# A change to a kernel

A Trainium2 kernel in raw Bass. Each change is traced through the code before it is run; then its result is given, and at the end why.

## The inputs

From the reference program:

~~~python
kernel_name = 'mk_hybrid_d1_jaxref_r8_9dc3aa'
~~~

The reference program's inputs, by name, type and shape:

~~~text
L0_attn_a_x: float32 [4, 512, 128]
L0_attn_a_W_q: float32 [64, 128]
L0_attn_a_W_k: float32 [64, 128]
L0_attn_a_W_v: float32 [1024, 128]
L0_attn_a_W_nudge: float32 [16, 4, 4]
L0_attn_a_chamber_bonus: float32 [16, 16]
L0_attn_a_W_out: float32 [128, 1024]
L0_attn_a_simple_roots: float32 [4, 4]
L0_attn_b_Wq: float32 [128, 128]
L0_attn_b_Wk: float32 [128, 128]
L0_attn_b_Wv: float32 [128, 128]
L0_attn_b_Wo: float32 [128, 128]
L0_attn_b_gn_w: float32 [128]
L0_attn_b_gn_b: float32 [128]
L0_ffn_router_DE: float32 [128, 8]
L0_ffn_w_in_shared_FD: float32 [256, 128]
L0_ffn_w_out_shared_DF: float32 [128, 256]
L0_ffn_w_swiglu_FD: float32 [256, 128]
L0_ffn_w_in_eDF: float32 [8, 128, 256]
L0_ffn_w_swiglu_eDF: float32 [8, 128, 256]
L0_ffn_w_out_eFD: float32 [8, 256, 128]
~~~

## The kernel

This version passes the check below. Parts that the changes do not touch are left out, as marked.

~~~python
import numpy as np
import concourse.bass as bass
from concourse import mybir
from contextlib import ExitStack
def hybrid_block_kernel(nc: bass.Bass, x_in: bass.AP, w_qk: bass.AP, w_qk_rows: bass.AP, fold: bass.AP,
                        w_v: bass.AP, bonus: bass.AP, w_out: bass.AP, ret_qkv: bass.AP, ret_o: bass.AP,
                        gn: bass.AP, router: bass.AP, ffn_in: bass.AP, ffn_out: bass.AP,
                        consts: bass.AP, out: bass.AP):
    F32 = mybir.dt.float32
    BF16 = mybir.dt.bfloat16
    I32 = mybir.dt.int32
    ALU = mybir.AluOpType
    ACT = mybir.ActivationFunctionType
    AX = mybir.AxisListType
    P = 128
    B, T, D = x_in.shape
    TT = T // P
    NT = B * TT
    H = 16
# ... lines 20 to 23 left out
    J = TT * H
    DK = 4
# ... lines 26 to 28 left out
    E = router.shape[1]
    U = E + 1
    FF = ffn_in.shape[1] // (2 * U)
    EPS = 1e-5
# ... lines 33 to 38 left out
    NS = -(-((2 * NT * P + E * (P - 1)) // P) // NB) * NB
# ... lines 40 to 42 left out
    with ctx:
        def sb(name, shape, dt=F32):
            return ctx.enter_context(nc.sbuf_tensor(name, shape, dt))
        def sem(name):
            return ctx.enter_context(nc.semaphore(name))
        x = sb("x", [P, NT, D])
        cst = sb("cst", [P, consts.shape[1]])
        ident = cst[:, 0:128]
        causal = cst[:, 128:256]
        groupavg = cst[:, 256:384]
        statemask = cst[:, 384:512]
        qkdecay = cst[:, 512:768]
        order = cst[:, 768:776]
        decay128 = cst[:, 832:833]
        keyheads = cst[:, 833:837]
        tileno = cst[:, 837:837 + NS]
        queryheads = cst[:, 837 + NS:841 + NS]
# ... lines 60 to 64 left out
        rqkv = sb("rqkv", [P, 3 * D])
        rwo = sb("rwo", [P, D])
        gnw = sb("gnw", [P, 2])
        wproj = sb("wproj", [P, 4 * H * DK])
        wrows = sb("wrows", [H * DK, 2 * D])
        wfold = sb("wfold", [H * DK, 2 * H * DK])
        wv = sb("wv", [P, H * DV])
        wo = sb("wo", [P, 2 * NG, D])
        slots = sb("slots", [P, 2 * NT], I32)
        expert = sb("expert", [P, NS], I32)
        ints = sb("ints", [P, E], I32)
        ones = sb("ones", [P, P])
        zrow = sb("zrow", [P, D + 2])
        homes = sb("homes", [P, 2 * NT + NS], I32)
        home = sb("home", [P, NB], I32)
# ... lines 80 to 82 left out
        nv = sb("nv", [P, 3 * J])
        ny = sb("ny", [P, 3 * J])
        nt = sb("nt", [P, 3 * J])
        xn = sb("xn", [P, TT, D])
        xnT = sb("xnT", [P, T])
# ... lines 88 to 93 left out
        qt = sb("qt", [P, T], BF16)
        kt = sb("kt", [P, T], BF16)
        o = sb("o", [P, TT, HG * DV])
        ot = sb("ot", [P, 2, T])
# ... lines 98 to 114 left out
        bT = take(T)
        mT = take(T)
# ... lines 117 to 123 left out
        btab = sb("btab", [P, H, 16])
        blo = sb("blo", [P, J, 8])
        bdf = sb("bdf", [P, J, 8])
        qpart = sb("qpart", [P, 3, J * DK], BF16)
        kpart = sb("kpart", [P, 3, J * DK], BF16)
        mpart = sb("mpart", [P, 3, J], BF16)
        bpart = sb("bpart", [P, 3, J], BF16)
        bank = [ctx.enter_context(nc.psum_tensor(f"bank{i}", [P, 512], F32)) for i in range(8)]
        names = """
            x_loaded x_rest loads loads_v loads_late consts_ready zero_set zeroed finished stored phase seen
            fold_ready proj_ready xn_ready xn_turned xnT_ready qk_done qk_out qk_used v_done v_out
            dots_ready tanh_ready sig_used bonus_ready bonus_turned max_ready max_turned max_used
            k_cleared k_parts k_placed
# ... lines 137 to 144 stand in the diff
        fetched = [sem(f"fetched{b}") for b in range(B)]
        block = ctx.enter_context(nc.Block())
        def projected(eng):
            eng.drain().then_inc(S["phase"], 1)
            eng.wait_ge(S["phase"], 4)
        QB, KB, AVB, SB = bank[6], bank[7], bank[4:6], bank[0:4]
        BLK = [0, 512, 1024, 896]
        CHUNKS = [((0, 0),), ((1, 0), (3, 384)), ((2, 0),)]
        WIDTH = [512, 512, 256]
        TINY = 1e-38
        ve = nc.vector
        def rsqrt(v, y, t):
            ve.tensor_scalar(y.bitcast(I32), v.bitcast(I32), 1, None, ALU.logical_shift_right)
            ve.drain()
            ve.tensor_scalar(y.bitcast(I32), y.bitcast(I32), -1.0, float(0x5f3759df), ALU.mult, ALU.add)
            ve.drain()
            for _ in range(3):
                ve.tensor_tensor(t, y, y, ALU.mult)
                ve.drain()
                ve.scalar_tensor_tensor(t, t, -0.5, v, ALU.mult, ALU.mult)
                ve.drain()
                ve.scalar_tensor_tensor(y, t, 1.5, y, ALU.add, ALU.mult)
                ve.drain()
        def layernorm_stats(tiles):
# ... lines 169 to 175 left out
            inverse_deviations(slice(tiles[0], tiles[-1] + 1))
        def inverse_deviations(own):
            ve.tensor_scalar(nv[:, own], mv[:, own, 1], EPS, None, ALU.add)
            ve.drain()
            rsqrt(nv[:, own], lninv[:, own], nt[:, own])
        def normalise(b, outs, at=None):
            for t in range(TT):
                j = bass.ds(b * TT + t, 1)
                k = j if at is None else bass.ds(at + t, 1)
                last = ve.tensor_scalar(outs(t), x[:, j, :].rearrange("p a d -> p (a d)"),
                                        mv[:, k, 0:1].rearrange("p a d -> p (a d)"), lninv[:, k],
                                        ALU.subtract, ALU.mult)
            return last
        def normalise_early(b, part, rows):
            if part == 0:
                for t in range(TT):
                    ve.bn_stats(st6[:, t, :], x[:, bass.ds(b * TT + t, 1), :].rearrange("p a d -> p (a d)"))
                ve.drain()
                for t in range(TT):
                    ve.bn_aggr(mv[:, t, :], st6[:, t, :])
                ve.drain()
            elif part == 1:
                inverse_deviations(slice(0, TT))
                ve.drain()
            elif part == 2:
                normalise(b, lambda t: rows[:, 0, bass.ds(b * TT + t, 1), 0:D].rearrange("p a d -> p (a d)"),
                          at=0).then_inc(S["x_static"], 1)
        late_room = qks[:, :, :].rearrange("p s n -> p (s n)").bitcast(F32)
        rows_of = [v.rearrange("p (k t w) -> p k t w", k=2, t=NT)
                   for v in (big[:, 0:2 * NT * RW], late_room[:, STEPS * TT * P - 2 * NT * RW:STEPS * TT * P])]
        assert NT * RW <= NG * TT * HG * VW
        def proj_pe(pe):
            te = nc.tensor
            def project(b):
                pe.wait_ge(S["xn_ready"], b + 1)
                pe.sem_inc(S["seen"], 1)
                for t in range(TT):
                    last = te.transpose(bank[0][:, t * P:(t + 1) * P], xn[:, t, :], ident)
# ... lines 214 to 216 left out
                for t in range(TT):
                    last = te.matmul(bank[1 + t // 2][:, (t % 2) * 256:(t % 2) * 256 + 256],
                                     xnT[:, t * P:(t + 1) * P], wproj[:, :], start=True, stop=True)
# ... lines 220 to 222 left out
                for n in range(2 * TT):
                    pe.wait_ge(S["v_out"], b * 2 * TT + n + 1)
                    te.matmul(bank[3 + n % 2][:, :], xnT[:, (n // 2) * P:(n // 2 + 1) * P],
                              wv[:, (n % 2) * 512:(n % 2 + 1) * 512], start=True, stop=True)\
                        .then_inc(S["v_done"], 1)
            def turn_max(b):
                pe.wait_ge(S["max_ready"], b + 1)
                pe.wait_ge(S["max_used"], b + 1)
                pe.sem_inc(S["seen"], 1)
                for t in range(TT):
                    last = te.transpose(bank[6][:, t * H:(t + 1) * H], mT[0:H, t * P:(t + 1) * P],
                                        ident[0:H, 0:H])
                last.then_inc(S["max_turned"], 1)
            def turn_bonus(b):
                pe.wait_ge(S["bonus_ready"], b + 1)
                pe.sem_inc(S["seen"], 1)
                for t in range(TT):
                    last = te.transpose(bank[5][0:H, t * P:(t + 1) * P],
                                        bont[:, t * H:(t + 1) * H], ident)
# ... lines 242 to 244 left out
            te.matmul(bank[0][:, 0:64], wrows[:, 0:D], wfold[:, 0:64], start=True, stop=True)
            te.matmul(bank[0][:, 64:128], wrows[:, D:2 * D], wfold[:, 64:128], start=True, stop=True)\
                .then_inc(S["fold_ready"], 1)
            pe.wait_ge(S["proj_ready"], 1)
            pe.sem_inc(S["xn_turned"], 1)
# ... lines 250 to 259 left out
        def proj_act(act):
            se = nc.scalar
            act.wait_ge(S["fold_ready"], 1)
            se.activation(wproj[:, 128:256], bank[0][:, 0:128], ACT.Copy).then_inc(S["proj_ready"], 1)
            act.sem_inc(S["qk_out"], 1)
            act.sem_inc(S["v_out"], 2)
# ... lines 266 to 270 left out
            def copy_x(b):
                act.wait_ge(S["xn_turned"], b + 2)
                se.activation(xnT[:, :], bank[0][:, :], ACT.Copy).then_inc(S["xnT_ready"], 1)
            def copies(b):
                act.wait_ge(S["qk_done"], b + 1)
                act.wait_ge(S["qk_used"], b + 1)
                for half in range(2):
                    src = bank[1 + half][:, :].rearrange("p (t k g c) -> p t (k g) c", t=2, k=4, g=NG)
                    dst = qk.rearrange("p k (g t r) d -> p t (k g) (r d)", g=NG, t=TT)
                    dsq = sq.rearrange("p (k g t c) -> p t (k g) c", k=3, g=NG, t=TT)
                    for t in range(2):
                        se.activation(dsq[:, 2 * half + t], src[:, t, 0:3 * NG], ACT.Square)
                        last = se.activation(dst[:, 2 * half + t], src[:, t], ACT.Copy)
                last.then_inc(S["qk_out"], 1)
            def values(b, half):
                for n in range(half * TT, (half + 1) * TT):
                    act.wait_ge(S["v_done"], b * 2 * TT + n + 1)
                    for g in range(2):
                        last = se.activation(V[:, b, 2 * (n % 2) + g, n // 2, :, 0:DV],
                                             bank[3 + n % 2][:, g * 256:(g + 1) * 256]
                                             .rearrange("p (r w) -> p r w", r=HG), ACT.Copy)
                    last.then_inc(S["v_out"], 1)
            act.sem_inc(S["sig_used"], 1)
            act.wait_ge(S["k_cleared"], 1)
            def batch(b, final=False):
                copies(b)
                values(b, 0)
                values(b, 1)
                if not final:
                    copy_x(b + 1)
                tanh(b)
                act.wait_ge(S["k_parts"], b + 1)
                for slots_, i in (((0, 12, 20), 0), ((4, 16), 1), ((8,), 2)):
                    d = ks[:, bass.ds(b * NG, NG), :].rearrange("p g (q s) -> p (g q) s", s=SLOT)
                    for c in slots_:
                        last = se.activation(d[:, :, c:c + DK],
                                             kpart[:, i, :].rearrange("p (j w) -> p j w", w=DK), ACT.Copy)
                last.then_inc(S["k_placed"], 1)
# ... lines 309 to 329 left out
        def proj_pool(pool):
            ge = nc.gpsimd
# ... lines 332 to 339 left out
            ge.tensor_copy(homes[:, :], rowno).then_inc(S["zero_set"], 1)
# ... lines 341 to 348 left out
            with pool.Fori(0, B) as b:
                pool.wait_ge(S["tanh_ready"], b + 1)
                pool.sem_inc(S["seen"], 1)
# ... lines 352 to 366 left out
                pool.sem_inc(S["sig_used"], 1)
                pool.wait_ge(S["bonus_turned"], b + 1)
                pool.sem_inc(S["seen"], 1)
# ... lines 370 to 375 left out
        def proj_dve(dve):
            ve.memset(qs.rearrange("p s n -> p (s n)"), 0.0)
            dve.wait_ge(S["x_loaded"], 2 * 16)
            ve.tensor_copy(identb[:, :], ident).then_inc(S["consts_ready"], 1)
            layernorm_stats(range(TT))
            dve.sem_inc(S["qk_used"], 1)
            dve.sem_inc(S["k_placed"], 1)
            dve.sem_inc(S["max_used"], 1)
            dve.sem_inc(S["bonus_turned"], 1)
            def scale(b):
                dve.wait_ge(S["xn_turned"], b + 1)
                dve.sem_inc(S["seen"], 1)
                normalise(b, lambda t: xn[:, t, :]).then_inc(S["xn_ready"], 1)
# ... lines 389 to 392 left out
            def main(b, first=False):
# ... lines 394 to 403 left out
                ve.tensor_tensor(by4(dots), qk[:, 3], wide(rk), ALU.mult).then_inc(S["dots_ready"], 1)
# ... lines 405 to 411 left out
                dve.sem_inc(S["seen"], 1)
                split(ve, kv, kpart, res)
                dve.sem_inc(S["k_parts"], 1)
# ... lines 415 to 419 left out
            def scan(b):
                dve.wait_ge(S["bonus_turned"], b + 2)
                dve.sem_inc(S["seen"], 1)
# ... lines 423 to 427 left out
            def place_max(b):
                dve.wait_ge(S["max_turned"], b + 1)
                ve.tensor_scalar(mneg.rearrange("p (g t r) -> p t g r", g=NG, t=TT),
                                 bank[6][:, 0:J].rearrange("p (t g r) -> p t g r", t=TT, g=NG),
                                 -1.0, None, ALU.mult).then_inc(S["max_used"], 1)
# ... lines 433 to 459 left out
        def turn(te, s, to, src):
# ... lines 461 to 463 left out
            last.then_inc(S["turned"], 1)
# ... lines 465 to 472 left out
        def average(pe, te, s, g, tiles=range(TT)):
# ... lines 474 to 530 left out
        def attn_act(act):
            se = nc.scalar
            act.sem_inc(S["expd"], 4)
# ... lines 534 to 551 left out
        def attn_pool(pool):
            ge = nc.gpsimd
            def mask(s, g):
                for c, at, n in ((0, BLK[0], 1), (1, BLK[1], 2), (2, BLK[2], 1)):
                    pool.wait_ge(S["expd"], 12 * s + 3 * g + c + 5)
                    pool.sem_inc(S["seen"], 1)
# ... lines 558 to 560 left out
                    last = ge.affine_select(out=blk, in_=blk, compare_op=ALU.is_ge, fill=0.0, base=0,
                                            pattern=[[0, n], [1, P]] if n > 1 else [[1, P]],
                                            channel_multiplier=-1)
# ... lines 564 to 567 left out
        def attn_dve(dve):
            dve.sem_inc(S["normed"], 2)
            dve.sem_inc(S["added"], 1)
            def norm(s, g, first=False):
# ... lines 572 to 577 left out
                ve.tensor_tensor(o[:, :, g * DV:(g + 1) * DV], sums[:, :, 0:DV],
                                 rec[:, :].rearrange("p (t w) -> p t w", w=1).to_broadcast([P, TT, DV]),
                                 ALU.mult).then_inc(S["normed"], 1)
                ve.drain()
            def add(s):
# ... lines 583 to 587 left out
            def operands(s, c):
                dve.wait_ge(S["turned"], 2 * s + c + 1)
# ... lines 590 to 621 left out
        def room2(n):
            late[0] += n
            assert late[0] <= STEPS * TT * HG * VW
            return big[:, late[0] - n:late[0]]
# ... lines 626 to 651 left out
        def route_dve(dve, f):
# ... lines 653 to 676 left out
            ve.tensor_tensor(pick[2][:, :, :], pick[0][:, :, :], pick[1][:, :, :], ALU.add).then_inc(S["picked"], 1)
# ... lines 678 to 731 left out
        def route_pe(pe, f):
# ... lines 733 to 751 left out
            te.matmul(bank[4][:, 0:NT * E], causal, either, start=True, stop=True).then_inc(S["counted"], 1)
        def route_act(act, f):
            se = nc.scalar
            rows = rows_of[f]
            for b in range(B):
# ... lines 757 to 759 left out
                se.activation(xT2[b % 2], bank[b % 2][:, :], ACT.Copy).then_inc(S["x_copied"], 1)
# ... lines 761 to 763 left out
            se.activation(gts[:, :, :], top[:, :, :], ACT.Tanh, scale=0.5).then_inc(S["gated"], 1)
        def scatter_pool(pool, f):
            pool.wait_ge(S["routed"], f + 1)
            pool.wait_ge(S["zeroed"], 4 * 16)
            for t in range(NT):
                for k in range(2):
                    c = k * NT + t
                    nc.gpsimd.indirect_dma_start(xg[f][:, :], bass.IndirectOffsetOnAxis(slots[:, c:c + 1], 0),
                                                 rows_of[f][:, k, t, :], None).then_inc(S["scattered"], 16)
        def results_pool(pool, f):
            base = f * (NT + NS) + NT
            with pool.Fori(0, NS // NB) as i:
                for k in range(NB):
                    pool.wait_ge(S["y_copied"], base + i * NB + k + 2)
                    pool.wait_ge(S["homed"], f * NS + i * NB + k + 1)
                    pool.sem_inc(S["seen"], 1)
                    nc.gpsimd.indirect_dma_start(yg[f][:, :], bass.IndirectOffsetOnAxis(home[:, k:k + 1], 0),
                                                 ys[:, k, :], None).then_inc(stored_y[k], 16)
        def fetch_dve(dve, f, b):
            dve.wait_ge(fetched[b], 16 * 2 * (f + 1))
            for k in range(2):
                last = ve.tensor_tensor(x[:, b * TT:(b + 1) * TT, :], x[:, b * TT:(b + 1) * TT, :],
                                        back[:, b * TT:(b + 1) * TT, k, :], ALU.add)
                if k == 0:
                    ve.drain()
            return last
# ... lines 790 to 802 left out
        def units_sp(sp, f):
            for base, turns, shared in units_of(f):
# ... lines 805 to 808 left out
                with sp.Fori(0, turns) as i:
                    for k in range(NB):
                        j = i * NB + k
                        sp.wait_ge(S["u_copied"], base + j + 1)
# ... lines 813 to 822 left out
        def units_pe(pe, f):
# ... lines 824 to 826 left out
            for base, turns, shared in units_of(f):
# ... lines 828 to 834 left out
                def turn_x(i, k):
                    pe.wait_ge(loaded[k], 16 * (base // NB + i + 1))
                    pe.wait_ge(S["u_copied"], base + i * NB + k + NB - 1)
                    te.transpose(XTB[k % 2][:, 0:P], xs[:, k, 0:D], ident).then_inc(S["u_turned"], 1)
                def mid(i, k, w):
                    pe.wait_ge(S["u_copied"], base + i * NB + k + 1 + NB)
                    pe.wait_ge(S["hidden"], base + i * NB + k + 1)
                    te.matmul(MID[k][:, :], xT[:, k, :], wff[:, w, :], start=True, stop=True)\
                        .then_inc(S["mids"], 1)
                def turn_h(i, k):
                    pe.wait_ge(S["hidden"], base + i * NB + k + 1 + NB)
                    pe.wait_ge(S["h_copied"], base + i * NB + k + 1)
                    for c in range(2):
                        last = te.transpose(HTB[:, c * P:(c + 1) * P], hid[:, k, c * P:(c + 1) * P], ident)
                    last.then_inc(S["h_turned"], 1)
                def down(i, k, w):
                    pe.wait_ge(S["h_copied"], base + i * NB + k + 2)
                    pe.wait_ge(S["y_copied"], base + i * NB + k + 1)
# ... lines 853 to 856 left out
                def slot(i, k, first, final):
                    if k < NB - 1:
                        turn_x(i, k + 1)
                    elif not final:
                        turn_x(i + 1, 0)
                    mid(i, k, whose[k])
                    if not first or k >= 2:
                        turn_h(*ago(i, k, 2))
                    if not first or k >= 3:
# ... lines 866 to 868 left out
                    elif not final:
# ... lines 870 to 879 left out
        def units_act(act, f):
            se = nc.scalar
            if f == 0:
                act.sem_inc(S["h_copied"], 1)
            for base, turns, shared in units_of(f):
                def copy_h(i, k):
                    act.wait_ge(S["h_turned"], base + i * NB + k + 1)
                    se.activation(hT[:, k, :], HTB[:, 0:FF], ACT.Copy).then_inc(S["h_copied"], 1)
                def slot(i, k, first, final):
                    act.wait_ge(S["mids"], base + i * NB + k + 1)
                    se.activation(tan[:, k, :], MID[k][:, 0:FF], ACT.Tanh, scale=0.5 if shared else gate[:, k, 0:1])\
                        .then_inc(S["tanhs"], 1)
                    if not first or k >= 2:
                        copy_h(*ago(i, k, 2))
                    if not shared and (not first or k >= 3):
                        result(*ago(i, k, 3))
                def result(i, k):
                    if not (f == 0 and isinstance(i, int) and i == 0):
                        act.wait_ge(stored_y[k], 16 * (f * NS // NB + i))
                    act.wait_ge(S["downs"], base + i * NB + k + 1)
                    se.activation(ys[:, k, :], OUTB[:, 0:D], ACT.Copy).then_inc(S["y_copied"], 1)
# ... lines 901 to 908 left out
        def units_dve(dve, f):
            if f == 0:
                dve.sem_inc(S["hidden"], NB)
                dve.sem_inc(S["y_copied"], 1)
                dve.sem_inc(S["u_copied"], NB)
            for base, turns, shared in units_of(f):
                def copy_x(i, k):
                    dve.wait_ge(S["u_turned"], base + i * NB + k + 1)
                    ve.tensor_copy(gate[:, k, 0:2], xs[:, k, D:D + 2])
                    if not shared:
                        ve.tensor_copy(gate[:, k, 2:3].bitcast(I32), xs[:, k, D + 2:RW].bitcast(I32))
                    ve.tensor_copy(xT[:, k, :], XTB[k % 2][:, 0:P]).then_inc(S["u_copied"], 1)
                def hide(i, k):
                    dve.wait_ge(S["tanhs"], base + i * NB + k + 1)
                    ve.scalar_tensor_tensor(tan[:, k, :], tan[:, k, :], 1.0, MID[k][:, 0:FF], ALU.add, ALU.mult)
                    ve.drain()
                    ve.scalar_tensor_tensor(hid[:, k, :], tan[:, k, :], 0.5 if shared else gate[:, k, 1:2],
                                            MID[k][:, FF:2 * FF], ALU.mult, ALU.mult).then_inc(S["hidden"], 1)
                def result(i, k):
                    dve.wait_ge(S["downs"], base + i * NB + k + 1)
                    xj = x[:, i * NB + k, :]
                    ve.tensor_tensor(xj, xj, OUTB[:, 0:D], ALU.add).then_inc(S["y_copied"], 1)
                def keep_home(i, k):
                    if not (f == 0 and isinstance(i, int) and i == 0):
                        dve.wait_ge(stored_y[k], 16 * (f * NS // NB + i))
                    ve.tensor_copy(home[:, k:k + 1], gate[:, k, 2:3].bitcast(I32)).then_inc(S["homed"], 1)
                def slot(i, k, first, final):
                    if k < NB - 1:
                        copy_x(i, k + 1)
                    elif not final:
                        copy_x(i + 1, 0)
                    if not shared and (not first or k >= 2):
                        keep_home(*ago(i, k, 2))
                    if not first or k >= 1:
                        hide(*ago(i, k, 1))
                    if shared and (not first or k >= 3):
                        result(*ago(i, k, 3))
                copy_x(0, 0)
                unit_loop(dve, turns, slot)
                hide(turns - 1, NB - 1)
                if not shared:
                    keep_home(turns - 1, NB - 2)
                    keep_home(turns - 1, NB - 1)
                for k in range(NB - 3, NB):
                    if shared:
# ... lines 954 to 998 stand in the diff
                ve.tensor_tensor(state, STB[:, 0:D], statemask, ALU.mult).then_inc(S["r_state"], 1)
# ... lines 1000 to 1005 stand in the diff
        def r_norm_dve(dve, b, n, part):
            if part == 0:
                dve.wait_ge(S["r_ycopied"], b + 1)
                ve.bn_stats(st6[:, NT, :], y)
                ve.drain()
                ve.bn_aggr(st[:, 8:10], st6[:, NT, :]).then_inc(S["r_stats"], 1)
                ve.drain()
            elif part == 1:
                dve.wait_ge(S["r_avg"], 2 * b + 1)
                ve.tensor_copy(st[:, 2:4], YB[n][:, 0:2])
                ve.drain()
                ve.tensor_tensor(dev, st[:, 8:9], mu, ALU.subtract)
                ve.drain()
                ve.tensor_tensor(dev, dev, dev, ALU.mult).then_inc(S["r_stats"], 1)
                ve.drain()
            elif part == 2:
# ... lines 1022 to 1031 stand in the diff
                ve.tensor_scalar(zT, y, aa, bb, ALU.mult, ALU.add).then_inc(S["r_z"], 1)
        def r_add_dve(dve, b, n):
            dve.wait_ge(S["r_out"], b + 1)
            xb = x[:, bass.ds(b * TT, TT), :]
            ve.tensor_tensor(xb, xb, YB[n][:, :].rearrange("p (t d) -> p t d", t=TT), ALU.add)\
                .then_inc(S["r_added"], 1)
        assert B == 4
        def retain_loop(eng, batch):
            batch(0, 0, True, False)
            with eng.Fori(0, (B - 2) // RS) as i:
                for n in (1, 0):
# ... lines 1043 to 1087 stand in the diff
                if part_ != 1:
                    normalise_early(B - 2, (0, None, 1, 2)[part_], rows_of[1])
            r_add_dve(dve, B - 1, (B - 1) % RS)
# ... lines 1091 to 1156 stand in the diff
            te.matmul(YB[n][:, at], groupavg, src, start=True, stop=True).then_inc(S["r_avg"], 1)
        def r_out_pe(pe, te, b, n):
            pe.wait_ge(S["r_z"], b + 1)
            for t in range(TT):
                last = te.matmul(YB[n][:, t * P:(t + 1) * P], zT[:, t * P:(t + 1) * P], rwo[:, :],
                                 start=True, stop=True)
            last.then_inc(S["r_out"], 1)
        def retain_pe(pe):
            te = nc.tensor
            def batch(b, n, first, final):
                o_ = 1 - n
# ... lines 1168 to 1240 stand in the diff
            x_src = x_in.rearrange("b (t p) d -> p b t d", p=P)
            for dst, src in ((x[:, 0:TT, :], x_src[:, 0]), (cst[:], consts)):
                sp.dma_start(dst, src).then_inc(S["x_loaded"], 16)
            early = ((wproj[:, 0:2 * H * DK], w_qk), (wrows[:], w_qk_rows), (wfold[:], fold),
                     (btab[:], bonus.partition_broadcast(P)), (wv[:], w_v))
            for dst, src in early[0:3]:
                sp.dma_start(dst, src).then_inc(S["loads"], 16)
            for b in range(1, B):
                sp.dma_start(x[:, b * TT:(b + 1) * TT, :], x_src[:, b]).then_inc(S["x_rest"], 16)
            for dst, src in early[3:]:
                sp.dma_start(dst, src).then_inc(S["loads_v"], 16)
            late = ((wo[:], w_out), (wr[:], router), (wff[:], ffn_in), (wfo[:], ffn_out),
                    (rqkv[:], ret_qkv), (rwo[:], ret_o), (gnw[:], gn))
# ... lines 1254 to 1256 left out
            for f in range(2):
# ... lines 1258 to 1261 left out
                with nc.allow_non_contiguous_dma(reason="a word of each slot's row"):
                    sp.dma_start(slot_rows[:, :, D + 2:RW].bitcast(I32),
# ... lines 1264 to 1273 left out
        def _(pe):
# ... lines 1275 to 1283 left out
        def _(act):
# ... lines 1285 to 1293 left out
        def _(pool):
# ... lines 1295 to 1303 left out
        def _(dve):
# ... lines 1305 to 1312 left out
            for b in range(B):
                fetch_dve(dve, 1, b).then_inc(S["finished"], 1)
def host_layout(i):
    H, DK, D, P, E = 16, 4, 128, 128, 8
    NT = i["L0_attn_a_x"].size // D // P
    NS = -(-((2 * NT * P + E * (P - 1)) // P) // 4) * 4
# ... lines 1319 to 1322 left out
    a["w_qk"] = np.concatenate([wq.T, wk.T], 1)
    a["w_qk_rows"] = np.concatenate([wq, wk], 1)
    fold = np.zeros((H * DK, 2 * H * DK), np.float32)
    for h in range(H):
        s = slice(h * DK, (h + 1) * DK)
        fold[s, s] = f("L0_attn_a_W_nudge")[h]
        fold[s, slice(H * DK + h * DK, H * DK + (h + 1) * DK)] = f("L0_attn_a_simple_roots").T
    a["fold"] = fold
    a["w_v"] = f("L0_attn_a_W_v").T
    a["bonus"] = f("L0_attn_a_chamber_bonus")
    a["w_out"] = f("L0_attn_a_W_out").T.reshape(8, P, D).transpose(1, 0, 2)
    a["ret_qkv"] = np.concatenate([f(f"L0_attn_b_W{n}").T for n in "qkv"], 1)
    a["ret_o"] = f("L0_attn_b_Wo").T
# ... lines 1336 to 1338 left out
    pairs.append(np.concatenate([f("L0_ffn_w_in_shared_FD").T, f("L0_ffn_w_swiglu_FD").T], 1))
    a["ffn_in"] = np.concatenate(pairs, 1)
    outs = [f("L0_ffn_w_out_eFD")[e] for e in range(E)] + [f("L0_ffn_w_out_shared_DF").T]
    a["ffn_out"] = np.concatenate([w.reshape(2, P, D).transpose(1, 0, 2).reshape(P, 2 * D) for w in outs], 1)
    gam = 1.0 - 2.0 ** (-5.0 - np.arange(H) * (8.0 / H))
    ch = np.repeat(gam, D // H)
    tok = np.arange(P)[:, None]
# ... lines 1346 to 1367 left out
~~~

## The check

Each version is built for the chip and then run in the instruction-level simulator with its race detector on. The run must end, and the outputs must be finite and agree with the reference within bounds. A version can fail by a data race, a semaphore race, a deadlock, NaN or inf, wrong values, a read of memory that it has not written, or a refusal by the build. The simulator fills memory that was never written with NaN and refuses most reads of bytes that still belong to an earlier tile. The race detector takes semaphore waits and drains, with what follows from them, as order. Queue order serves between TensorE's matmuls and transposes, except in the row-tile case below; on another engine it does not order a compute instruction's write after an earlier compute instruction's read, whatever the distance. It also counts as data races, when nothing orders them, two engines on one PSUM bank and 32-partition quadrant, reads included; two matmuls from different row tiles of one tiling mode into one bank and quadrant; and two Pool instructions in which different Q7 cores both read or both write the same 16 partitions, the cores being counted from each operand's start partition. A wait on an engine's compute instruction covers its earlier compute instructions. Most reads of SBUF or PSUM bytes last written under another tensor's name are refused, padding included.

## Change 1, to the kernel above

~~~diff
--- before.py
+++ after.py
@@ -137,8 +137,8 @@
             turned operands scored expd masked averaged normed o_turned o_copied outed added
             x_static x_turned x_copied x_kept f_scored picked counted gated mapped routed scattered
             u_turned u_copied mids tanhs hidden h_turned h_copied downs y_copied homed
-            r_zeroed r_xn r_turned r_xT r_qk r_v r_vspread r_decayed r_opT r_op r_opq r_scored r_masked
-            r_kv r_state r_summed r_ycopied r_stats r_avg r_var r_affine r_z r_out r_added"""
+            r_zeroed r_xn r_turned r_tables r_xT r_proj r_vspread r_decayed r_op r_scored r_masked r_copied r_selected
+            r_kv r_state r_applied r_summed r_ycopied r_stats r_avg r_var r_affine r_z r_out r_added"""
         S = {n: sem(n) for n in names.split()}
         loaded = [sem(f"loaded{k}") for k in range(4)]
         stored_y = [sem(f"stored_y{k}") for k in range(4)]
@@ -954,45 +954,40 @@
                         result(turns - 1, k)
         late[0] = 0
         RS = 2
-        qk_d = room2(RS * TT * 2 * D).rearrange("p (n t c) -> p n t c", n=RS, t=TT)
+        k_d = room2(RS * T).rearrange("p (n t c) -> p n t c", n=RS, t=TT)
+        v_tok = room2(RS * T).rearrange("p (n t c) -> p n t c", n=RS, t=TT)
         qT = room2(RS * T).rearrange("p (n c) -> p n c", n=RS)
-        qR = room2(RS * 4 * T).rearrange("p (n t r c) -> p n t r c", n=RS, t=TT, r=4)
-        kT = room2(RS * 4 * T).rearrange("p (n m c) -> p n m c", n=RS, m=4)
-        sT = room2(2 * H * P).rearrange("p (n m r q) -> p n m r q", n=2, m=4, r=4)
+        kT = room2(RS * T).rearrange("p (n c) -> p n c", n=RS)
+        qm = room2(RS * 4 * T).rearrange("p (n t m c) -> p n t m c", n=RS, t=TT, m=4)
+        sT = room2(2 * H * P).rearrange("p (n r m q) -> p n r m q", n=2, r=4, m=4)
         state = room2(D)
         stmp = room2(D)
+        decT = room2(2 * P).rearrange("p (k c) -> p k c", k=2)
+        half = room2(1)
         vm = room[:, 0:RS * TT * 4 * D].rearrange("p (n t m c) -> p n t m c", n=RS, t=TT, m=4)
         y = room[:, RS * TT * 4 * D:RS * TT * 4 * D + T]
         zT = room[:, RS * TT * 4 * D + T:RS * TT * 4 * D + 2 * T]
         st = sb("st", [P, 16])
-        SCB, YB, STB, QKB, VB = (bank[1], bank[2]), (bank[0], bank[7]), bank[5], (bank[4], bank[6]), bank[3]
-        def newton(e, v, y_, t):
-            e.tensor_scalar(y_.bitcast(I32), y_.bitcast(I32), -1.0, float(0x5f3759df), ALU.mult, ALU.add)
-            e.drain()
-            for _ in range(3):
-                e.tensor_tensor(t, y_, y_, ALU.mult)
-                e.drain()
-                e.tensor_tensor(t, t, v, ALU.mult)
-                e.drain()
-                e.tensor_scalar(t, t, -0.5, 1.5, ALU.mult, ALU.add)
-                e.drain()
-                e.tensor_tensor(y_, t, y_, ALU.mult)
-                e.drain()
+        SCB, YB, STB, PRB = (bank[1], bank[2], bank[5], bank[6]), (bank[0], bank[7]), bank[4], bank[3]
+        BY_DVE, BY_ACT = (0, 1), (2, 3)
         mu, avar, dev, msq, aa, bb = (st[:, i:i + 1] for i in range(2, 8))
         def r_scale_dve(dve, b):
             normalise(b, lambda t: xn[:, t, :]).then_inc(S["r_xn"], 1)
-        def r_decay_dve(dve, b, n, c):
-            dve.wait_ge(S["r_qk"], 2 * b + c + 1)
-            ve.tensor_tensor(qk_d[:, n, 2 * c:2 * c + 2, :],
-                             QKB[c][:, :].rearrange("p (t c) -> p t c", t=2),
-                             qkdecay.rearrange("p (t c) -> p t c", t=1).to_broadcast([P, 2, 2 * D]),
+        def r_decay_dve(dve, b, n, part):
+            dve.wait_ge(S["r_proj"], 4 * b + part + 1)
+            to, table = ((qT[:, n, :].rearrange("p (t c) -> p t c", t=TT), decT[:, 0, :]),
+                         (kT[:, n, :].rearrange("p (t c) -> p t c", t=TT), decT[:, 1, :]),
+                         (k_d[:, n, :, :], qkdecay[:, D:2 * D]))[part]
+            ve.tensor_tensor(to, PRB[:, :].rearrange("p (t c) -> p t c", t=TT),
+                             table.rearrange("p (t c) -> p t c", t=1).to_broadcast([P, TT, D]),
                              ALU.mult).then_inc(S["r_decayed"], 1)
-        def r_mask_dve(dve, b, t, m):
-            dve.wait_ge(S["r_scored"], (b * TT + t) * 4 + m + 1)
-            ve.tensor_tensor(sT[:, t % 2, m, :, :],
-                             SCB[m % 2][:, :].rearrange("p (h q) -> p h q", h=4),
-                             causal.rearrange("p (h q) -> p h q", h=1).to_broadcast([P, 4, P]),
-                             ALU.mult).then_inc(S["r_masked"], 1)
+        def r_mask_dve(dve, b, t):
+            dve.wait_ge(S["r_scored"], b * TT + t + 1)
+            for r in BY_DVE:
+                ve.tensor_tensor(sT[:, t % 2, r, :, :],
+                                 SCB[r][:, :].rearrange("p (h q) -> p h q", h=4),
+                                 causal.rearrange("p (h q) -> p h q", h=1).to_broadcast([P, 4, P]),
+                                 ALU.mult).then_inc(S["r_masked"], 1)
         def r_state_dve(dve, b, t):
             dve.wait_ge(S["r_kv"], b * (TT - 1) + t + 1)
             if t == 0:
@@ -1000,6 +995,7 @@
             else:
                 ve.tensor_tensor(stmp, STB[:, 0:D], statemask, ALU.mult)
                 ve.drain()
+                dve.wait_ge(S["r_applied"], b * (TT - 2) + t)
                 ve.scalar_tensor_tensor(state, state, decay128, stmp, ALU.mult, ALU.add)\
                     .then_inc(S["r_state"], 1)
             ve.drain()
@@ -1022,10 +1018,8 @@
                 dve.wait_ge(S["r_avg"], 2 * b + 2)
                 ve.tensor_copy(msq, YB[n][:, 2:3])
                 ve.drain()
-                ve.scalar_tensor_tensor(nv[:, TT:TT + 1], msq, EPS, avar, ALU.add, ALU.add)
-                ve.drain()
-                ve.tensor_scalar(ny[:, TT:TT + 1].bitcast(I32), nv[:, TT:TT + 1].bitcast(I32), 1, None,
-                                 ALU.logical_shift_right).then_inc(S["r_var"], 1)
+                ve.scalar_tensor_tensor(nv[:, TT:TT + 1], msq, EPS, avar, ALU.add, ALU.add)\
+                    .then_inc(S["r_var"], 1)
                 ve.drain()
             else:
                 dve.wait_ge(S["r_affine"], b + 1)
@@ -1043,45 +1037,46 @@
                     batch(i * RS + 2 - n, n, False, False)
             batch(B - 1, 1, False, True)
         def retain_dve(dve):
-            dve.sem_inc(S["r_masked"], 2)
             def batch(b, n, first, final):
                 o_ = 1 - n
                 for t in range(TT):
-                    for r in range(4):
-                        if t < TT - 1:
-                            r_mask_dve(dve, b, t + 1, r)
-                        elif not final:
-                            r_mask_dve(dve, b + 1, 0, r)
-                        if r == 0 and t > 0:
-                            r_state_dve(dve, b, t - 1)
-                        if not final:
-                            if (t, r) == (0, 0):
-                                r_scale_dve(dve, b + 1)
-                            if (t, r) in ((1, 1), (1, 3)):
-                                r_decay_dve(dve, b + 1, o_, r // 2)
-                        if not first:
-                            if (t, r) in ((0, 1), (1, 0), (2, 0), (3, 0)):
-                                r_norm_dve(dve, b - 1, o_, t)
-                            if (t, r) == (3, 2):
-                                r_add_dve(dve, b - 1, o_)
-                        if n == 0 and not first or final:
-                            if (t, r) in ((0, 3), (1, 2), (2, 2)):
-                                normalise_early(b - 2, t, rows_of[1])
+                    if t > 0:
+                        r_state_dve(dve, b, t - 1)
+                    if t < TT - 1:
+                        r_mask_dve(dve, b, t + 1)
+                    elif not final:
+                        r_mask_dve(dve, b + 1, 0)
+                    if not final:
+                        if t == 0:
+                            r_scale_dve(dve, b + 1)
+                        elif t == 1:
+                            r_decay_dve(dve, b + 1, o_, 0)
+                            r_decay_dve(dve, b + 1, o_, 1)
+                        elif t == 2:
+                            r_decay_dve(dve, b + 1, o_, 2)
+                    if not first:
+                        r_norm_dve(dve, b - 1, o_, t)
+                        if t == TT - 1:
+                            r_add_dve(dve, b - 1, o_)
+                    if (n == 0 and not first or final) and t < TT - 1:
+                        normalise_early(b - 2, t, rows_of[1])
                 ve.drain()
             fetch_dve(dve, 0, 0)
             ve.drain()
             layernorm_stats(range(TT))
             ve.drain()
             r_scale_dve(dve, 0)
-            for b in range(1, B):
+            fetch_dve(dve, 0, 1)
+            for part in range(3):
+                if part == 0:
+                    dve.wait_ge(S["r_tables"], 1)
+                r_decay_dve(dve, 0, 0, part)
+            for b in range(2, B):
                 fetch_dve(dve, 0, b)
-            for c in range(2):
-                r_decay_dve(dve, 0, 0, c)
+            r_mask_dve(dve, 0, 0)
             ve.drain()
             layernorm_stats(range(TT, NT))
             ve.drain()
-            for r in range(4):
-                r_mask_dve(dve, 0, 0, r)
             retain_loop(dve, batch)
             for part_ in range(4):
                 r_norm_dve(dve, B - 1, (B - 1) % RS, part_)
@@ -1091,66 +1086,87 @@
             ve.drain()
         def retain_pool(pool):
             ge = nc.gpsimd
+            def select(b, t):
+                for i, r in enumerate(BY_ACT):
+                    pool.wait_ge(S["r_copied"], (b * TT + t) * len(BY_ACT) + i + 1)
+                    pool.sem_inc(S["seen"], 1)
+                    ge.affine_select(out=sT[:, t % 2, r, :, :], in_=sT[:, t % 2, r, :, :], compare_op=ALU.is_ge,
+                                     fill=0.0, base=0, pattern=[[0, 4], [1, P]], channel_multiplier=-1)\
+                        .then_inc(S["r_selected"], 1)
             def affine(b):
                 pool.wait_ge(S["r_var"], b + 1)
                 pool.sem_inc(S["seen"], 1)
-                newton(ge, nv[:, TT:TT + 1], ny[:, TT:TT + 1], nt[:, TT:TT + 1])
+                ge.tensor_tensor(ny[:, TT:TT + 1], nv[:, TT:TT + 1], half, ALU.pow)
+                pool.drain()
                 ge.tensor_tensor(aa, ny[:, TT:TT + 1], gnw[:, 0:1], ALU.mult)
                 pool.drain()
                 ge.tensor_tensor(bb, mu, aa, ALU.mult)
                 pool.drain()
                 ge.tensor_tensor(bb, gnw[:, 1:2], bb, ALU.subtract).then_inc(S["r_affine"], 1)
                 pool.drain()
+            def batch(b, n, first, final):
+                for t in range(TT):
+                    if t < TT - 1:
+                        select(b, t + 1)
+                    elif not final:
+                        select(b + 1, 0)
+                    if t == 2 and not first:
+                        affine(b - 1)
+            ge.memset(half, -0.5)
             ge.memset(room[:, 0:RS * TT * 4 * D], 0.0).then_inc(S["r_zeroed"], 1)
-            with pool.Fori(0, B) as b:
-                affine(b)
+            select(0, 0)
+            retain_loop(pool, batch)
+            affine(B - 1)
         def r_turn_pe(pe, te, b):
             pe.wait_ge(S["r_xn"], b + 1)
+            pe.wait_ge(S["r_vspread"], b + 1)
             for t in range(TT):
-                last = te.transpose(VB[:, t * P:(t + 1) * P], xn[:, t, :], ident)
+                last = te.transpose(PRB[:, t * P:(t + 1) * P], xn[:, t, :], ident)
             last.then_inc(S["r_turned"], 1)
-        def r_project_pe(pe, te, b, c):
-            if c == 0:
+        def r_project_pe(pe, te, b, part):
+            if part == 0:
                 pe.wait_ge(S["r_xT"], b + 1)
-                pe.wait_ge(S["r_opq"], b + 1)
-            for t in (2 * c, 2 * c + 1):
-                last = te.matmul(QKB[c][:, (t % 2) * 2 * D:(t % 2 + 1) * 2 * D], xnT[:, t * P:(t + 1) * P],
-                                 rqkv[:, 0:2 * D], start=True, stop=True)
-            last.then_inc(S["r_qk"], 1)
-            if c == 1:
+            else:
+                pe.wait_ge(S["r_decayed"], 3 * b + part)
+            if part < 2:
+                last = te.matmul(PRB[:, :], rqkv[:, part * D:(part + 1) * D], xnT[:, :], start=True, stop=True)
+            else:
                 for t in range(TT):
-                    last = te.matmul(VB[:, t * P:(t + 1) * P], xnT[:, t * P:(t + 1) * P], rqkv[:, 2 * D:3 * D],
-                                     start=True, stop=True)
-                last.then_inc(S["r_v"], 1)
-        def r_operands_pe(pe, te, b, n):
-            pe.wait_ge(S["r_decayed"], 2 * b + 2)
-            for c in range(2):
-                for t in range(TT):
-                    last = te.transpose(QKB[c][:, t * P:(t + 1) * P], qk_d[:, n, t, c * D:(c + 1) * D], ident)
-                last.then_inc(S["r_opT"], 1)
-        def r_score_pe(pe, te, b, n, t, m):
-            pe.wait_ge(S["r_masked"], (b * TT + t) * 4 + m + 1)
-            te.matmul(SCB[m % 2][:, :], kT[:, n, m, t * P:(t + 1) * P],
-                      qR[:, n, t, :, :].rearrange("p r c -> p (r c)"), start=True, stop=True)\
-                .then_inc(S["r_scored"], 1)
-        def r_average_pe(pe, te, b, n, t, r):
+                    last = te.matmul(PRB[:, t * P:(t + 1) * P], xnT[:, t * P:(t + 1) * P],
+                                     rqkv[:, (part - 1) * D:part * D], start=True, stop=True)
+            last.then_inc(S["r_proj"], 1)
+        def r_score_pe(pe, te, b, n, t):
+            if t == 0:
+                pe.wait_ge(S["r_op"], b + 1)
+                pe.wait_ge(S["r_decayed"], 3 * b + 2)
+            pe.wait_ge(S["r_masked"], (b * TT + t) * len(BY_DVE) + len(BY_DVE))
+            pe.wait_ge(S["r_copied"], (b * TT + t) * len(BY_ACT))
+            for r in range(4):
+                own = slice(32 * r, 32 * r + 32)
+                last = te.matmul(SCB[r][:, :], kT[own, n, t * P:(t + 1) * P],
+                                 qm[own, n, t, :, :].rearrange("p m c -> p (m c)"), start=True, stop=True)
+            last.then_inc(S["r_scored"], 1)
+        def r_average_pe(pe, te, b, n, t):
             tok = slice(t * P, (t + 1) * P)
-            if r == 0:
-                pe.wait_ge(S["r_masked"], (b * TT + t) * 4 + 4 + 2)
-                pe.sem_inc(S["seen"], 1)
+            if t == 0:
+                pe.wait_ge(S["r_vspread"], b + 2)
+            pe.wait_ge(S["r_masked"], (b * TT + t + 2) * len(BY_DVE))
+            pe.wait_ge(S["r_selected"], (b * TT + t + 1) * len(BY_ACT))
             for m in range(4):
-                last = te.matmul(YB[n][32 * r:32 * r + 32, tok], vm[:, n, t, m, 32 * r:32 * r + 32],
-                                 sT[:, t % 2, m, r, :], start=(m == 0), stop=(m == 3 and t == 0))
-            if t > 0 and r == 3:
+                for r in range(4):
+                    last = te.matmul(YB[n][32 * r:32 * r + 32, tok], vm[:, n, t, m, 32 * r:32 * r + 32],
+                                     sT[:, t % 2, r, m, :], start=(m == 0), stop=(m == 3 and t == 0))
+            if t > 0:
                 pe.wait_ge(S["r_state"], b * (TT - 1) + t)
                 last = te.matmul(YB[n][:, tok], state, qT[:, n, tok], start=False, stop=True)
-            if t == TT - 1 and r == 3:
-                last.then_inc(S["r_summed"], 1)
+                last.then_inc(S["r_applied" if t < TT - 1 else "r_summed"], 1)
         def r_state_pe(pe, te, b, n, t):
-            for m in range(4):
-                last = te.matmul(STB[:, 0:D], qk_d[:, n, t, D:2 * D], vm[:, n, t, m, :],
-                                 start=(m == 0), stop=(m == 3))
-            last.then_inc(S["r_kv"], 1)
+            if t == 0:
+                pe.wait_ge(S["r_decayed"], 3 * b + 3)
+                pe.wait_ge(S["r_vspread"], b + 2)
+            pe.wait_ge(S["r_state"], b * (TT - 1) + t)
+            te.matmul(STB[:, 0:D], k_d[:, n, t, :], v_tok[:, n, t, :], start=True, stop=True)\
+                .then_inc(S["r_kv"], 1)
         def r_stat_pe(pe, te, b, n, part_):
             pe.wait_ge(S["r_stats"], 2 * b + part_ + 1)
             src, at = ((st[:, 8:10], slice(0, 2)), (st[:, 4:5], slice(2, 3)))[part_]
@@ -1168,73 +1184,90 @@
                 if not first:
                     pe.wait_ge(S["r_added"], b)
                 for t in range(TT):
-                    for r in range(4):
-                        if t < TT - 1:
-                            r_score_pe(pe, te, b, n, t + 1, r)
-                        elif not final:
-                            pe.wait_ge(S["r_op"], 4 * (b + 1) + r + 1)
-                            r_score_pe(pe, te, b + 1, o_, 0, r)
-                        if (t, r) == (0, 0):
-                            pe.wait_ge(S["r_vspread"], b + 1)
-                        r_average_pe(pe, te, b, n, t, r)
-                        if r == 3 and t < TT - 1:
-                            r_state_pe(pe, te, b, n, t)
-                        if not final:
-                            if (t, r) == (0, 2):
-                                r_turn_pe(pe, te, b + 1)
-                            if (t, r) in ((1, 0), (1, 2)):
-                                r_project_pe(pe, te, b + 1, r // 2)
-                            if (t, r) == (2, 0):
-                                r_operands_pe(pe, te, b + 1, o_)
-                        if not first:
-                            if (t, r) in ((0, 3), (1, 3)):
-                                r_stat_pe(pe, te, b - 1, o_, t)
-                            if (t, r) == (3, 1):
-                                r_out_pe(pe, te, b - 1, o_)
+                    if t < TT - 1:
+                        r_score_pe(pe, te, b, n, t + 1)
+                    elif not final:
+                        r_score_pe(pe, te, b + 1, o_, 0)
+                    if t < TT - 1:
+                        r_state_pe(pe, te, b, n, t)
+                    if not final and t in (1, 2):
+                        r_project_pe(pe, te, b + 1, 2 * (t - 1))
+                    r_average_pe(pe, te, b, n, t)
+                    if not final:
+                        if t == 0:
+                            r_turn_pe(pe, te, b + 1)
+                        elif t in (1, 2):
+                            r_project_pe(pe, te, b + 1, 2 * (t - 1) + 1)
+                    if not first:
+                        if t < 2:
+                            r_stat_pe(pe, te, b - 1, o_, t)
+                        elif t == TT - 1:
+                            r_out_pe(pe, te, b - 1, o_)
+            for k in range(2):
+                last = te.transpose(STB[:, k * P:(k + 1) * P], qkdecay[:, k * D:(k + 1) * D], ident)
+            last.then_inc(S["r_turned"], 1)
             r_turn_pe(pe, te, 0)
-            for c in range(2):
-                r_project_pe(pe, te, 0, c)
-            r_operands_pe(pe, te, 0, 0)
-            for r in range(4):
-                pe.wait_ge(S["r_op"], r + 1)
-                r_score_pe(pe, te, 0, 0, 0, r)
+            for part in range(4):
+                r_project_pe(pe, te, 0, part)
+            r_score_pe(pe, te, 0, 0, 0)
             retain_loop(pe, batch)
             for part_ in range(2):
                 r_stat_pe(pe, te, B - 1, (B - 1) % RS, part_)
             r_out_pe(pe, te, B - 1, (B - 1) % RS)
         def retain_act(act):
             se = nc.scalar
-            act.sem_inc(S["r_opq"], 1)
             act.sem_inc(S["r_added"], 1)
+            act.sem_inc(S["r_masked"], len(BY_DVE))
+            act.sem_inc(S["r_vspread"], 1)
             act.wait_ge(S["r_zeroed"], 1)
-            def prepare(b, n):
-                act.wait_ge(S["r_turned"], b + 1)
-                se.activation(xnT[:, :], VB[:, :], ACT.Copy).then_inc(S["r_xT"], 1)
-                act.wait_ge(S["r_v"], b + 1)
-                vs = VB[:, :].rearrange("p (t r m c) -> p t m r c", t=TT, r=4, m=4)
+            def copies(b, t):
+                act.wait_ge(S["r_scored"], b * TT + t + 1)
+                for r in BY_ACT:
+                    se.activation(sT[:, t % 2, r, :, :].rearrange("p m q -> p (m q)"), SCB[r][:, :], ACT.Copy)\
+                        .then_inc(S["r_copied"], 1)
+            def turned(b):
+                act.wait_ge(S["r_turned"], b + 2)
+                se.activation(xnT[:, :], PRB[:, :], ACT.Copy).then_inc(S["r_xT"], 1)
+            def queries(b, n, heads):
+                act.wait_ge(S["r_decayed"], 3 * b + 1)
+                for m in heads:
+                    last = se.activation(qm[:, n, :, m, :], qT[:, n, :].rearrange("p (t c) -> p t c", t=TT),
+                                         ACT.Copy, scale=keyheads[:, m:m + 1])
+                if 3 in heads:
+                    last.then_inc(S["r_op"], 1)
+            def values(b, n):
+                act.wait_ge(S["r_proj"], 4 * b + 4)
+                se.activation(v_tok[:, n, :, :].rearrange("p t c -> p (t c)"), PRB[:, :], ACT.Copy)
+                vs = PRB[:, :].rearrange("p (t r m c) -> p t m r c", t=TT, r=4, m=4)
                 for m in range(4):
                     last = se.activation(vm[:, n, :, m, :].rearrange("p t (r m c) -> p t m r c", r=4, m=4)[:, :, m],
                                          vs[:, :, m], ACT.Copy)
                 last.then_inc(S["r_vspread"], 1)
-                act.wait_ge(S["r_opT"], 2 * b + 1)
-                for r in range(4):
-                    se.activation(qR[:, n, :, r, :], QKB[0][:, :].rearrange("p (t c) -> p t c", t=TT), ACT.Copy,
-                                  scale=queryheads[:, r:r + 1])
-                act.wait_ge(S["r_opT"], 2 * b + 2)
-                for m in range(4):
-                    if m == 3:
-                        se.activation(qT[:, n, :], QKB[0][:, :], ACT.Copy)
-                    se.activation(kT[:, n, m, :], QKB[1][:, :], ACT.Copy, scale=keyheads[:, m:m + 1])\
-                        .then_inc(S["r_op"], 1)
-                act.sem_inc(S["r_opq"], 1)
             def batch(b, n, first, final):
-                if not final:
-                    prepare(b + 1, 1 - n)
+                for t in range(TT):
+                    if t < TT - 1:
+                        copies(b, t + 1)
+                    elif not final:
+                        copies(b + 1, 0)
+                    if not final:
+                        if t == 0:
+                            turned(b + 1)
+                        elif t == 1:
+                            queries(b + 1, 1 - n, (0, 1))
+                        elif t == 2:
+                            queries(b + 1, 1 - n, (2, 3))
+                        else:
+                            values(b + 1, 1 - n)
                 act.wait_ge(S["r_summed"], b + 1)
                 if not first:
                     act.wait_ge(S["r_z"], b)
                 se.activation(y, YB[n][:, :], ACT.Copy).then_inc(S["r_ycopied"], 1)
-            prepare(0, 0)
+            act.wait_ge(S["r_turned"], 1)
+            se.activation(decT.rearrange("p k c -> p (k c)"), STB[:, 0:2 * P], ACT.Copy).then_inc(S["r_tables"], 1)
+            turned(0)
+            queries(0, 0, (0, 1, 2, 3))
+            values(0, 0)
+            copies(0, 0)
             retain_loop(act, batch)
         @block.sync
         def _(sp):
~~~

### Trace

1. The diff in order.
- Names: `r_qk r_v r_opT r_opq` go; `r_tables r_proj r_copied r_selected r_applied` come.
- Buffers carved from `big`: `k_d, v_tok, qT, kT, qm, sT, state, stmp, decT, half`. Banks: SCB = 1, 2, 5, 6; YB = 0, 7; STB = 4; PRB = 3. `newton` goes.
- DVE: `r_decay_dve` in three parts, `r_mask_dve` for r = 0, 1, `r_state_dve` waits on `r_applied`, the variance seed shift goes, and the batch order changes.
- Pool: `select`, `pow`, its own `retain_loop`.
- PE: table transposes, four projections through bank 3, row-tiled scores, a single kv matmul.
- ACT: seeds, `copies`, `turned`, `queries`, `values`.

2. Space. With T=512, RS=2, H=16 the new total is 1024 (k_d) + 1024 + 1024 + 1024 + 4096 (qm) + 4096 (sT) + 128 + 128 + 256 + 1 = 12801 words. The old one was 2048 + 1024 + 4096 + 4096 + 4096 + 256 = 15616. It shrinks, so `room2`'s assert holds.

3. Algebra. Parts 0 and 1 give `rqkv[:, part*D:...]` transposed times `xnT`, which is [channel, token]. `decT[:, k]` is `qkdecay` transposed, so it matches. Part 2 is K and part 3 is V, token-major. Old scores masked k by head m and q by group r. New ones take rows 32r..32r+31 and mask q by `keyheads[:, m]`, the same product provided the masks are 0/1. The old `qT` copy was unscaled and fed the same sum, which agrees with that. `sT` is [r, m] and the average reads `sT[:, t % 2, r, m, :]`. The old sum of `vm` over m is V, now `v_tok`.

4. Do row tiles collide? Row tile r writes only `SCB[r]`, four separate banks. The Trainium skill's PSUM page forbids different row tiles in one bank and quadrant; no such pair exists here. The start partitions 0, 32, 64 and 96 are legal row positions.

5. Score handshake, g = 4b+t. PE waits `r_masked` >= 2g+2 and `r_copied` >= 2g. At g=0 these are 2 (the ACT seed) and 0. At g=5 they are 12 and 10: five masks plus the seed, and five copies. At g=15: 32 and 30. The average waits `r_masked` 2g+4 and `r_selected` 2g+2, the values after mask g and select g. Could DVE increments stand in for the seed at g=0? DVE masks only after `r_scored` >= 1, behind PE's wait, so only the seed meets it.

6. `sT[t % 2]` reuse: copies and masks for g+2 wait `r_scored` g+3. PE issues that score after average g, so those reads are covered, and average g had itself waited for Pool's in-place select. The select keeps q - p >= 0, which is causal.

7. Bank 3 chain. Turn(b) waits `r_vspread` b+1 (seed 1, then one per `values`). ACT copies on `r_turned` b+2, the extra one being the tables. Part 0 waits `r_xT` b+1. Parts 1, 2, 3 wait `r_decayed` 3b+1, 3b+2, 3b+3, each after DVE's read. `values` waits `r_proj` 4b+4. Every writer and reader alternates.

8. State. PE kv(t) waits `r_state` 3b+t, so STB has been read. The average for t=1 waits 3b+1 and increments `r_applied`. DVE's t=1 update waits 2b+1, and t=2 waits 2b+2. The t=0 overwrite waits `r_kv` 3b+1, issued by PE after the last batch's average 3. No update overtakes a read.

9. Other double buffers. `queries(b+1)` writes `qm[1-n]` after `copies(b, 2)`, hence after all scores of b-1. `values(b+1)` follows score(b+1, 0), after average(b-1, 3). `qT`, `kT` and `k_d` of the other half are written after `r_proj` of b+1, later than PE's reads of b-1; ACT's reads of the old `qT` precede `r_op`, which PE awaited. `xn` is rewritten after mask(b, 1), whose score follows turn(b). `xnT` is rewritten after turn(b+1), behind every project(b).

10. Deadlock, middle batch b=1. PE t=0: score(1,1), kv 0, average 0, turn(2). ACT: copies(1,1), turned(2). DVE: mask(1,1), scale(2), norm 0. Turn(2) needs `r_xn`, which DVE gives with no PE step beyond score(1,1). At t=1 DVE runs state 0, mask(1,2), decay 0, decay 1; the latter needs part 1, after average 1, whose mask, select and state 0 are done. At t=2 DVE's state 1 needs `r_applied` 3 from average 1, already issued. Decay 2 needs part 2, which PE issues after kv 2 on state 1. At t=3 score(2,0) needs `r_op` 3 (ACT's t=2). Pool runs affine(0) after select(1,3), needing norm part 2 at DVE t=2; norm part 3 follows. It closes. In batch 3 the `not final` branches drop on all engines alike; Pool's last affine is outside.

11. Accumulation in YB. The loop now has m outside and r inside. Each r is its own quadrant, so `start` at m=0 clears only that quadrant's bits; other token columns are finished. The full-width state matmul with start=False finds its bits set by m=0..3 and adds.

12. Pool arithmetic. `half` is memset by Pool ahead of the memset that signals `r_zeroed`; ACT waits that, then signals `r_copied`, which Pool awaits before any affine. That orders the read of `half`. The operands of `pow` are SBUF fp32 [P, 1], no PSUM. The input is variance plus EPS, positive, so a power of -0.5 is finite. The Trainium skill does not say whether Pool takes `pow` in this form, so some build risk remains.

13. Start of the phase. Old PE first waited `r_xn`; now it transposes into bank 4 with no printed wait. Is an earlier reader of bank 4 open? The units phase binds XTB, MID, HTB and OUTB on lines left out, and the phase entry is left out too. Readers of MID and HTB are awaited through `hidden` and `h_copied`; only the last OUTB read by ACT would be open, if OUTB were bank 4. Printed lines do not show it. Likewise `decT` and `half` sit at words 12544 to 12800 of `big`, high above the 4192-word rows, with unit offsets left out. STB's later reuse is closed: kv 0 waits `r_vspread` 2, after ACT's `decT` copy.

14. Forecast. No printed line yields a fault: handshakes, counts and algebra agree. The riskiest new access is the unguarded table transpose into bank 4; its later side is closed by `pe.wait_ge(S["r_vspread"], b + 2)`, its earlier side lies in omitted lines. `pow` on Pool comes next. A pass is expected.

Verdict before the run: it passes the check (chance of passing: 72 in 100).

### Result

The version passed the check. It also gave the right result on a Trainium2 chip.

## Why change 1 passed

A near version failed with a data race:

~~~text
PsumBankConflict: PSUM bank conflict (core 0): Activation READ(bank0) and the earlier PE WRITE(bank0) both use PSUM bank 0, partitions 0-31, and nothing orders them: the earlier instruction is PE instruction #1868 and engine Activation is only synchronized with PE instructions through #1851.
Prior Instruction I-2173 :  PE Matmult wait:S[r_state]>=3 out=[dt.float32@bank0_set+384:[[512, 128], [1, 128]]] in=[dt.float32@big_set+2432:[[16640, 128], [1, 128]], dt.float32@big_set+12288:[[16640, 128], [1, 128]]] start_tensor_calc=False stop_tensor_calc=True tile_size=(128, 128) tile_position=(0, 0)  update:S[r_applied]++1
[cut]
~~~

From that version to this one:

~~~diff
--- before.py
+++ after.py
@@ -996,5 +996,5 @@
                 ve.tensor_tensor(stmp, STB[:, 0:D], statemask, ALU.mult)
                 ve.drain()
-                dve.wait_ge(S["r_applied"], b * (TT - 1) + t)
+                dve.wait_ge(S["r_applied"], b * (TT - 2) + t)
                 ve.scalar_tensor_tensor(state, state, decay128, stmp, ALU.mult, ALU.add)\
                     .then_inc(S["r_state"], 1)
@@ -1160,7 +1160,5 @@
                 pe.wait_ge(S["r_state"], b * (TT - 1) + t)
                 last = te.matmul(YB[n][:, tok], state, qT[:, n, tok], start=False, stop=True)
-                last.then_inc(S["r_applied"], 1)
-            if t == TT - 1:
-                pe.sem_inc(S["r_summed"], 1)
+                last.then_inc(S["r_applied" if t < TT - 1 else "r_summed"], 1)
         def r_state_pe(pe, te, b, n, t):
             if t == 0:
~~~

The place that could most easily break is the handover of the finished YB bank. ACT reads the whole bank in `se.activation(y, YB[n][:, :], ACT.Copy)` after `act.wait_ge(S["r_summed"], b + 1)`. At t = 3 PE adds `state` times `qT` with the matmul that completes the batch's sum in that bank, and `last.then_inc(S["r_applied" if t < TT - 1 else "r_summed"], 1)` puts the increment on that matmul, so the wait covers it.

The near version used `pe.sem_inc(S["r_summed"], 1)` after it. The PSUM page says a semaphore op runs on the sequencer, which waits only for dispatch, so it is no completion signal. The message agrees: the matmul with `wait:S[r_state]>=3`, output `bank0_set+384` and `update:S[r_applied]++1` is batch 0, t = 3. It is PE #1868, while Activation is synchronized only through #1851. The message does not print the ACT instruction; likely it is the copy to `y`.

Moving the increment leaves two `r_applied` counts per batch (t = 1, 2), so DVE's wait is `b * (TT - 2) + t`: 1 and 2 in batch 0, 3 and 4 in batch 1. The old factor `TT - 1` would ask for 4 at batch 1, t = 1, when only 3 can come; that mix was not run.

The trace in hindsight. Steps 5 to 10 carried the forecast, and step 8 has the `r_applied` counts right: 2b+1 and 2b+2. The gap is that no step traces `r_summed`, the handover that failed in the near version; step 14 names the bank 4 transposes as riskiest instead. The message confirms the layout behind step 2: `state` at word 12288 of `big`. Step 3 assumed 0/1 head masks, step 12 left Pool `pow` open, and step 13 rested on left-out lines about bank 4 and the phase entry. The simulator pass settles these for the checker; the chip run shows that `pow` builds and gives the right result there. A right chip result does not by itself prove bank 4 ordered on every run.

To carry over. When a PE result is handed to another engine, check that the increment sits on the last matmul itself, on a later one or on a drain, and not on a separate `sem_inc` with no drain or covering wait before it. When an increment moves to another semaphore, recount every wait on the first one per batch.
